# A change to a kernel

A Trainium2 kernel in Tile for eight cores. Each change is traced through the code before it is run; then its result is given, and at the end why.

## The inputs

From the reference program:

~~~python
kernel_name = 'mk_hybrid_d1_jaxref_r4_1f7057'
~~~

The reference program's inputs, by name, type and shape, before any split over the cores:

~~~text
L0_attn_a_x: bfloat16 [16, 512, 256]
L0_attn_a_Wq: bfloat16 [256, 256]
L0_attn_a_bq: bfloat16 [256]
L0_attn_a_Wk: bfloat16 [256, 256]
L0_attn_a_bk: bfloat16 [256]
L0_attn_a_Wv: bfloat16 [256, 256]
L0_attn_a_bv: bfloat16 [256]
L0_attn_a_Wo: bfloat16 [256, 256]
L0_attn_a_bo: bfloat16 [256]
L0_attn_b_Wqkv: bfloat16 [256, 768]
L0_attn_b_Wo: bfloat16 [256, 256]
L0_ffn_g_info: bfloat16 [12, 2, 256]
L0_ffn_W_qkv: bfloat16 [256, 768]
L0_ffn_W_proj: bfloat16 [256, 256]
L0_ffn_b_proj: bfloat16 [256]
~~~

## The kernel

This version passes the check below. Parts that the changes do not touch are left out, as marked.

~~~python
import ml_dtypes
import numpy as np
import concourse.bass as bass
import concourse.tile as tile
from concourse import mybir
BF = mybir.dt.bfloat16
F32 = mybir.dt.float32
ALU = mybir.AluOpType
ACTF = mybir.ActivationFunctionType
AX = mybir.AxisListType
NT = 4
H = 16
EPS = 1e-5
VW = 17
def input_shard_spec():
    return {"L0_attn_a_x": (("core_a", "core_b", "hbm"), None, None)}
def _tables():
# ... lines 18 to 21 left out
    cap = np.where(keep > 0, 3e38, 0.0).astype(np.float32)
# ... lines 23 to 36 left out
    bfpack = np.concatenate(
        [ident, cap, ind.reshape(128, -1), indp.reshape(128, -1), -0.5 * indp.reshape(128, -1),
         expand.reshape(128, -1)], axis=1
    )
    f32pack = np.concatenate([np.cos(ang), np.sin(ang), ident, eo], axis=1)
# ... lines 42 to 44 left out
class K:
    pass
def kernel(tc: tile.TileContext, ins: dict, outs: list) -> None:
    nc = tc.nc
# ... lines 49 to 55 stand in the diff
    nc = tc.nc
    E = mybir.EngineType
    k = K()
# ... lines 59 to 61 left out
    xsrc = ins["L0_attn_a_x"]
    xin = [cst.tile([128, NT, 256], BF, name=f"xin{b}") for b in range(2)]
    xv = xsrc[0].rearrange("(t p) c -> p t c", p=128)
    bft = cst.tile([128, tabs["bf"].shape[1]], BF, name="bft")
# ... lines 66 to 68 left out
    x32 = [cst.tile([128, NT, 256], F32, name=f"x32_{b}") for b in range(2)]
    raw = x32[1][:].rearrange("p t c -> p (t c)").bitcast(BF).rearrange("p (i o c) -> p i o c", i=4, o=2)
    wnames = ["Wq", "Wk", "Wv", "Wo"]
    def loadraw(i, eng):
        eng.dma_start(
            out=raw[:, i], in_=ins["L0_attn_a_" + wnames[i]][:, :].rearrange("(o p) c -> p o c", p=128)
        )
    rows = cst.tile([1, 3, 256], BF, name="rows")
# ... lines 77 to 93 left out
    wfo = loadw("ffn_W_proj", 256)
    nc.sync.dma_start(out=f32t[:], in_=f32t_d[:, :])
    wb = loadw("attn_b_Wqkv", 768)
    wbo = loadw("attn_b_Wo", 256)
    ident = bft[:, 0:128]
    cap = bft[:, 128:256]
# ... lines 100 to 121 left out
    wT = {
        n: cst.tile([128, 2, H, 32] if i < 2 else [128, 2, 256], BF, name="T" + n) for i, n in enumerate(wnames)
    }
    for n in ("Wq", "Wk"):
        nc.gpsimd.memset(wT[n][:, :, :, 16:32], 0.0)
    def mm(shape, dt, name):
        return k.pmm.tile(shape, dt, tag="mm", name=name)
    def w_transpose(i):
        n = wnames[i]
        ps = mm([128, 2, 256], BF, "psw")
        for ic in range(2):
            for oc in range(2):
                nc.tensor.transpose(
                    ps[:, ic, oc * 128 : (oc + 1) * 128], raw[:, i, oc, ic * 128 : (ic + 1) * 128], ident
                )
        if i < 2:
            nc.scalar.copy(wT[n][:, :, :, 0:16], ps[:].rearrange("p i (h d) -> p i h d", h=H))
        elif i == 2:
            nc.vector.tensor_copy(wT[n][:], ps[:])
        else:
            nc.vector.tensor_copy(wT[n][:], ps[:])
    xcur = [xin[0], xin[1]]
    rstash = cst.tile([128, 768], F32, name="rstash")
    bqk = cst.tile([128, 2, 4], F32, name="bqk")
# ... lines 146 to 155 stand in the diff
        mv = wk.tile([128, NT, 2], F32, tag="mv", name="mv")
        rs = wk.tile([128, NT, 2], F32, tag="rs", name="rs")
        xn = wk.tile([128, NT, 256], BF, tag="xn", name="xn")
        s.xT = wk.tile([128, 2, 512], BF, tag="xT", name="xT")
        def stats(t0):
            for t in (t0, t0 + 1):
                nc.vector.bn_stats(st[:, t, :], x[:, t, :])
            for t in (t0, t0 + 1):
                nc.vector.bn_aggr(mv[:, t, :], st[:, t, :])
            nc.vector.tensor_scalar_add(rs[:, t0 : t0 + 2, 1], mv[:, t0 : t0 + 2, 1], EPS)
            nc.gpsimd.tensor_tensor(rs[:, t0 : t0 + 2, 0], rs[:, t0 : t0 + 2, 1], mhalf[:, 0:2], op=ALU.pow)
        def norm(t0, eng=nc.vector):
            for t in (t0, t0 + 1):
                eng.tensor_scalar(
                    xn[:, t, :], x[:, t, :], mv[:, t, 0:1], rs[:, t, 0:1], op0=ALU.subtract, op1=ALU.mult
                )
        def rest(t0, done=False):
            if not done:
                norm(t0)
            ps = mm([128, 2, 256], BF, "psx")
            for t in range(2):
                for c in range(2):
                    nc.tensor.transpose(
                        ps[:, c, t * 128 : (t + 1) * 128], xn[:, t0 + t, c * 128 : (c + 1) * 128], ident
                    )
            evac(s.xT[:, :, t0 * 128 : (t0 + 2) * 128], ps[:])
        rest.norm = norm
        return stats, rest
    def proj_T(xT, w, col, name):
        ps = mm([128, 512], F32, name)
        for c in range(2):
            nc.tensor.matmul(ps[:], w[:, c, col : col + 128], xT[:, c, :], start=c == 0, stop=c == 1)
# ... lines 188 to 193 stand in the diff
                    nc.tensor.matmul(
                        ps[:, t, :], s.xT[:, c, (t0 + t) * 128 : (t0 + t + 1) * 128], w[:, c, col : col + 256],
                        start=c == 0, stop=c == 1,
                    )
            d = dst[:, t0 : t0 + 2, 0:H, 0:16]
            src = ps[:].rearrange("p t (h d) -> p t h d", h=H)
            if bias is None:
                nc.vector.tensor_copy(d, src)
            else:
                for t in range(2):
# ... lines 204 to 210 stand in the diff
        nc.gpsimd.memset(va[:, :, H, :], 0.0)
        return va
    class Shift:
        def __init__(self):
            self.prod = [pp.tile([128, 3, 512], BF, tag="P", name="prod") for _ in range(4)]
            self.pk = wk.tile([16, 512], F32, tag="pk", name="pk", bufs=1)
            self.u = wk.tile([16, 512], F32, tag="u", name="u", bufs=1)
            self.crow = wk.tile([16, 512], BF, tag="crow", name="crow", bufs=1)
        def norm(self, i):
            ps = mm([16, 512], F32, "psn")
            for j in range(4):
                nc.tensor.matmul(
                    ps[:], (indl if i == 2 else indp)[:, j, :], self.prod[j][:, i, :], start=j == 0, stop=j == 3
                )
            return ps
        def kmax(self):
            ps = self.norm(0)
            nc.vector.tensor_tensor_scan(
                self.pk[:], ps[:], zer[:].to_broadcast([16, 512]), 0.0, op0=ALU.max, op1=ALU.max
            )
        def root(self):
            ps = self.norm(1)
# ... lines 233 to 242 left out
        s.qk = lambda quad, g: (s.k[32 * g : 32 * g + 32, quad, :], s.q[32 * g : 32 * g + 32, quad, :])
        s.hq = lambda quad, g: 4 * quad + g
    def prologue(s, s1):
        stats, rest = layernorm_T(0, s, nc.scalar.copy)
        stats1, rest1 = layernorm_T(1, s1, nc.vector.tensor_copy)
        spin = wk.tile([128, 512], BF, tag="xT", name="spin")
# ... lines 249 to 277 left out
        sh = Shift()
        def proj(ps, n, j, s=s):
            w = wT[n][:].rearrange("p i h d -> p i (h d)")
            for c in range(2):
                nc.tensor.matmul(
                    ps, w[:, c, j * 128 : (j + 1) * 128], s.xT[:, c, :], start=c == 0, stop=c == 1
                )
# ... lines 285 to 299 left out
        sh.kmax()
        for j in range(4):
# ... lines 302 to 304 left out
            else:
                nc.scalar.activation(s.q[:, j, :], qps[j][:], ACTF.Identity, bias=bcol)
            for i in (2, 3) if j == 3 else (j - 1,) if j else ():
                nc.vector.tensor_tensor(sh.prod[i][:, 1], s.q[:, i], s.q[:, i], op=ALU.mult)
                e = nc.vector if i == 3 else nc.gpsimd
                e.tensor_tensor(sh.prod[i][:, 2], s.q[:, i], s.k[:, i], op=ALU.mult)
        second("Wk", 1, s1.k)
        sh.root()
        second("Wq", 0, s1.q)
        sh.row()
        for j in range(4):
            nc.tensor.matmul(qps[j][:], expand[:, j, :], sh.crow[:], start=False, stop=True, skip_group_check=True)
        for j in range(4):
            bcol = bqk[:, 0, j : j + 1]
            if j % 2:
                nc.vector.tensor_scalar_add(s.q[:, j, :], qps[j][:], bcol)
# ... lines 321 to 361 stand in the diff
            s.qe[32 * g : 32 * g + 32, quad % 2, quad // 2, :],
        )
        s.hq = lambda quad, g: 8 * (quad // 2) + 2 * g + quad % 2
    def split_eo(s, hf):
        for e in range(2):
            nc.vector.tensor_scalar_mul(
                s.qe[:, e, :, hf * 256 : hf * 256 + 256], s.qp[:, :, hf * 256 : hf * 256 + 256], eo[:, e : e + 1]
            )
    def half_proj(s, w, col, hf):
        ps = mm([128, 2, 256], F32, "psqk")
        for c in range(2):
            for i in range(2):
                nc.tensor.matmul(
                    ps[:, c, :], w[:, i, col + c * 128 : col + c * 128 + 128],
                    s.xT[:, i, hf * 256 : hf * 256 + 256], start=i == 0, stop=i == 1,
                )
        return ps
    def qk_alloc(s):
        s.k = wk.tile([128, 2, 512], BF, tag="k4", name="k2")
        s.qp = wk.tile([128, 2, 512], BF, tag="q2", name="q2")
        s.qe = wk.tile([128, 2, 2, 512], BF, tag="q4", name="qeo")
    def qk_f(s, hf):
# ... lines 384 to 399 stand in the diff
                for c in range(2):
# ... lines 401 to 407 stand in the diff
        y = wk.tile([128, 64], F32, tag="ny", name="ny")
        tt = wk.tile([128, 64], F32, tag="nt", name="nt")
        yi = y[:].bitcast(mybir.dt.int32)
        nc.vector.tensor_scalar(yi, n2.bitcast(mybir.dt.int32), 1, None, op0=ALU.logical_shift_right)
        nc.vector.tensor_scalar(yi, yi, -1.0, float(0x5F3759DF), op0=ALU.mult, op1=ALU.add)
        for _ in range(2):
            if b:
                nc.vector.scalar_tensor_tensor(tt[:], y[:], -0.5, y[:], op0=ALU.mult, op1=ALU.mult)
                nc.vector.tensor_tensor(tt[:], tt[:], n2, op=ALU.mult)
                nc.vector.scalar_tensor_tensor(y[:], tt[:], 1.5, y[:], op0=ALU.add, op1=ALU.mult)
            else:
                nc.gpsimd.tensor_tensor(tt[:], y[:], y[:], op=ALU.mult)
                nc.gpsimd.tensor_tensor(tt[:], tt[:], n2, op=ALU.mult)
                nc.gpsimd.tensor_scalar(tt[:], tt[:], -0.5, 1.5, op0=ALU.mult, op1=ALU.add)
                nc.gpsimd.tensor_tensor(y[:], tt[:], y[:], op=ALU.mult)
        if b:
# ... lines 424 to 441 stand in the diff
        h = slice(hf * 256, hf * 256 + 256)
# ... lines 443 to 481 stand in the diff
        with tc.collective(replica_groups=[list(range(8))], shared_outs=[every[:]], sems=1) as cc:
            inc = cc.remote_dma_broadcast_einops(
# ... lines 484 to 519 stand in the diff
            if not s.causal or t == 3:
                for quad in quads:
                    for g in range(4):
                        yield t, g, [(quad, kb) for kb in range(NT)]
            elif t == 0:
                for g in range(4):
                    yield t, g, [(quad, 0) for quad in quads]
            elif t == 1:
                for q0 in (0, 2):
                    for g in range(4):
                        yield t, g, [(q0 + i // 2, i % 2) for i in range(4)]
            else:
                for i in range(3):
                    for g in range(4):
# ... lines 534 to 544 stand in the diff
                for m, (t, g, segs) in enumerate(grp):
                    quad, kb = segs[j]
                    kk, qq = s.qk(quad, g)
                    nc.tensor.matmul(
                        sc[:, m, j * 128 : (j + 1) * 128], kk[:, kb * 128 : (kb + 1) * 128],
                        qq[:, t * 128 : (t + 1) * 128], start=True, stop=True,
# ... lines 551 to 583 stand in the diff
        return rstash[:, o : o + n]
    def av_mms(s, t, h, o, rhs):
        nkb = t + 1 if s.causal else NT
# ... lines 587 to 633 stand in the diff
                    for g in range(2):
                        nc.tensor.matmul(
                            ps[:, c, :], O[:, g, 8 * c : 8 * c + 8, :].rearrange("p h d -> p (h d)"), ident,
                            start=g == 0, stop=g == 1,
                        )
            else:
                ps = mm([128, 2, 128], BF, "pso")
                for c in range(2):
                    nc.tensor.transpose(
# ... lines 643 to 650 stand in the diff
                    nc.tensor.matmul(
                        ps[:, i, :], oT[:, c, (t0 + i) * 128 : (t0 + i + 1) * 128], wo[:, c, :],
                        start=c == 0, stop=c == 1,
# ... lines 654 to 714 stand in the diff
            inc = cc.remote_dma_broadcast_einops(
                every[:], xin[b][:, t, :], remote_sem=cc.sems[0], repeat="R p f -> S p R f"
            )
            cc.wait_inc(cc.sems[0], inc, acquire=[every[:]])
        for r0, eng in ((0, nc.sync), (4, nc.scalar if b else nc.sync)):
            eng.dma_start(
                out=outs[0].rearrange("(r b) s c -> s b r c", b=2)[t * 128 : (t + 1) * 128, b, r0 : r0 + 4],
# ... lines 722 to 727 stand in the diff
        grow = cst.tile([1, 256], BF, name="grow")
        nc.vector.tensor_tensor(gsq[:], rows[:, 2, :], rows[:, 2, :], op=ALU.mult)
        nc.vector.reduce_sum(gn[:], gsq[:].rearrange("o (h d) -> o h d", h=H), axis=AX.X)
        nc.gpsimd.tensor_tensor(gn2[:], gn[:], mhalf[0:1, 0:16], op=ALU.pow)
        nc.vector.tensor_tensor(
# ... lines 733 to 739 stand in the diff
        gcol = cst.tile([128, 2], F32, name="gcol")
        nc.vector.tensor_copy(gcol[:], ps[:])
        for c in range(2):
            nc.vector.tensor_scalar_mul(gq[:, c, :], ind[:, c, :], gcol[:, c : c + 1])
        wv = wb[:, :, 0:512].rearrange("p i (h u d) -> p i h u d", u=2, d=8)
        wrv = wbr[:].rearrange("p i (h u d) -> p i h u d", u=2, d=8)
# ... lines 746 to 833 stand in the diff
            prologue(L1[0], L1[1])
        with (
# ... lines 836 to 839 stand in the diff
~~~

## The check

Each version is built for the chip and then run in the instruction-level simulator with its race detector on. The run must end, and the outputs must be finite and agree with the reference within bounds. A version can fail by a data race, a semaphore race, a deadlock, NaN or inf, wrong values, a read of memory that it has not written, or a refusal by the build. The simulator fills memory that was never written with NaN and refuses most reads of bytes that still belong to an earlier tile. Tile gives a tile its slot at its first write; tiles of one tag take their slots in the order in which the code first writes them, while other ready work may be reordered; a deadlock over slots is found when the kernel is built.

## Change 1, to the kernel above

~~~diff
--- before.py
+++ after.py
@@ -49,7 +49,7 @@
     with (
         tc.tile_pool(name="cst", bufs=1) as cst,
         tc.tile_pool(name="wk", bufs=2) as wk,
-        tc.tile_pool(name="pp", bufs=31) as pp,
+        tc.tile_pool(name="pp", bufs=30) as pp,
     ):
         _emit(tc, ins, outs, cst, wk, pp)
 def _emit(tc, ins, outs, cst, wk, pp):
@@ -146,10 +146,15 @@
     wbr = cst.tile([128, 2, 512], BF, name="wbr")
     gq = cst.tile([128, 2, 16], BF, name="gq")
     roff = [0]
-    def WAIT(ns):
-        return (None, ns)
-    def MM(n, cols):
-        return (n * max(27, cols / 2.4 + 2.5), n * cols)
+    INF = float("inf")
+    tm = {}
+    class D:
+        def __init__(self, pe=0, dve=0, pool=0, dep=False, at=None, bank=None, lat=0, key=None):
+            self.pe, self.dve, self.pool, self.dep, self.at = pe, dve, pool, dep, at
+            self.bank, self.lat, self.key = bank, lat, key
+    def after(*key):
+        return lambda: tm.get(key, INF)
+    MM256 = 213
     def layernorm_T(b, s, evac):
         x = xcur[b]
         st = wk.tile([128, NT, 6], F32, tag="st", name="st")
@@ -188,6 +193,7 @@
         return ps
     def vproj(s, w, col, dst, bias=None):
         for t0 in (0, 2):
+            yield D(4 * MM256, 600 if bias is None else 680, bank="use", at=after("xT", s))
             ps = mm([128, 2, 256], F32, "psv")
             for t in range(2):
                 for c in range(2):
@@ -204,7 +210,6 @@
                     nc.vector.tensor_tensor(
                         d[:, t], src[:, t], bias.rearrange("p (h d) -> p h d", h=H), op=ALU.add
                     )
-            yield MM(4, 256)
     def valloc():
         va = wk.tile([128, NT, H + 1, VW], BF, tag="va", name="va")
         nc.gpsimd.memset(va[:, :, 0:H, 16:17], 1.0)
@@ -321,41 +326,43 @@
             else:
                 nc.scalar.activation(s.q[:, j, :], qps[j][:], ACTF.Identity, bias=bcol)
     def crit_a(s):
+        yield D()
         sh = Shift()
-        for i, a, c, eng in ((0, s.k, s.k, nc.gpsimd), (2, s.q, s.k, nc.gpsimd)):
+        def prod(i, a, c, eng):
             for j in range(4):
                 eng.tensor_tensor(sh.prod[j][:, i], a[:, j], c[:, j], op=ALU.mult)
-        yield WAIT(3500)
-        for j in range(4):
-            nc.vector.tensor_tensor(sh.prod[j][:, 1], s.q[:, j], s.q[:, j], op=ALU.mult)
-        yield WAIT(1500)
+        yield D(pool=4430)
+        prod(0, s.k, s.k, nc.gpsimd)
+        yield D(dve=1340)
+        prod(1, s.q, s.q, nc.vector)
+        yield D(4 * 427, 1116, dep=True, bank="use")
         sh.kmax()
-        yield MM(4, 512)
-        yield WAIT(1200)
+        yield D(pool=4430)
+        prod(2, s.q, s.k, nc.gpsimd)
+        yield D(4 * 427, 1530, bank="use")
         sh.root()
-        yield MM(4, 512)
-        yield WAIT(2000)
+        yield D(4 * 427, 600, dep=True, bank="use", lat=2600)
         sh.row()
-        yield MM(4, 512)
         for j in range(4):
             (nc.scalar if j % 2 else nc.sync).dma_start(
                 out=s.q[16:128:32, j, :], in_=sh.crow[4 * j : 4 * j + 4, :]
             )
+        yield D(dep=True, key=("qk", s))
     def w_vo():
-        w_transpose(2)
-        yield MM(4, 128)
-        w_transpose(3)
-        yield MM(4, 128)
+        for i in (2, 3):
+            yield D(4 * 107, 330, bank="use")
+            w_transpose(i)
     def add_bias(b, x, row):
         for t in range(NT):
+            yield D(pool=620)
             nc.gpsimd.tensor_tensor(x32[b][:, t], x[b][:, t], bc[:, row, :], op=ALU.add)
-            yield WAIT(600)
     def rest_a(b, s):
+        yield D(at=after("xT", s))
         s.v = valloc()
         yield from vproj(s, wT["Wv"], 0, s.v, bc[:, 0, :])
         yield from add_bias(b, xin, 1)
         s.xb = x32[b]
-        s.rested = True
+        yield D(dep=True, key=("rest", s))
     def eo_quads(s):
         s.qk = lambda quad, g: (
             s.k[32 * g : 32 * g + 32, quad // 2, :],
@@ -384,16 +391,18 @@
         if hf == 0:
             qk_alloc(s)
         for o, d in ((256, s.k), (0, s.qp)):
+            yield D(4 * MM256, 600, bank="use", at=after("xT%d" % hf, s))
             ps = half_proj(s, wf, o, hf)
             nc.vector.tensor_copy(d[:, :, hf * 256 : hf * 256 + 256], ps[:])
-            yield MM(4, 256)
+        yield D(dve=530)
         split_eo(s, hf)
         if hf:
             eo_quads(s)
     def sim_f(b, s):
+        yield D(dve=600, at=after("qk", s))
         sq = wk.tile([128, 2, 512], BF, tag="xn", name="sq")
         nc.vector.tensor_tensor(sq[:], s.qp[:], s.qp[:], op=ALU.mult)
-        yield WAIT(1000)
+        yield D(32 * 28, 3000 if b else 720, pool=0 if b else 2300, dep=True, bank="use")
         ps = mm([128, 2, NT, 16], F32, "pss")
         for t in range(NT):
             for i, (a, m) in enumerate(((sq, ind), (s.qp, gq))):
@@ -401,7 +410,6 @@
                     nc.tensor.matmul(
                         ps[:, i, t, :], a[:, c, t * 128 : (t + 1) * 128], m[:, c, :], start=c == 0, stop=c == 1
                     )
-        yield MM(32, 16)
         nd = wk.tile([128, 2, 64], F32, tag="nd", name="nd")
         nc.vector.tensor_copy(nd[:], ps[:].rearrange("p i t h -> p i (t h)"))
         n2 = nd[:, 0]
@@ -424,18 +432,18 @@
             nc.vector.tensor_tensor(y[:], y[:], nd[:, 1], op=ALU.mult)
         else:
             nc.gpsimd.tensor_tensor(y[:], y[:], nd[:, 1], op=ALU.mult)
-            yield WAIT(4000)
+            yield D(dve=250, dep=True)
         nc.vector.reduce_sum(
-            k.sim[:, 0, b * NT : (b + 1) * NT], y[:].rearrange("p (t h) -> p t h", t=NT), axis=AX.X
+            s.G.sim[:, 0, b * NT : (b + 1) * NT], y[:].rearrange("p (t h) -> p t h", t=NT), axis=AX.X
         )
+        yield D(dep=True, key=("sim", s))
     def rest_f(b, s):
-        if b == 0:
-            yield from sim_f(b, s)
+        yield D(at=after("xT", s))
         s.vr = valloc()
         yield from vproj(s, wf, 512, s.vr)
         yield from add_bias(b, x32, 2)
         s.xb = x32[b]
-        s.rested = True
+        yield D(dep=True, key=("rest", s))
     def qk_b(s, hf):
         if hf == 0:
             qk_alloc(s)
@@ -443,39 +451,40 @@
         for o, d in ((256, s.k), (0, s.qp)):
             ts = []
             for w, tab in ((wb, cosT), (wbr, sinT)):
+                yield D(4 * MM256, 600 if w is wb else 1070, bank="use", at=after("xT%d" % hf, s))
                 ts.append(wk.tile([128, 2, 256], BF, tag="t%d" % len(ts), name="trot"))
                 ps = half_proj(s, w, o, hf)
                 nc.vector.tensor_tensor(
                     ts[-1][:], ps[:], tab[:, h].unsqueeze(1).to_broadcast([128, 2, 256]), op=ALU.mult
                 )
-                yield MM(4, 256)
             nc.vector.tensor_tensor(d[:, :, h], ts[0][:], ts[1][:], op=ALU.add)
+        yield D(dve=530)
         split_eo(s, hf)
         if hf:
             eo_quads(s)
     def rest_b(b, s):
+        yield D(at=after("xT", s))
         s.v = valloc()
         yield from vproj(s, wb, 512, s.v)
         s.xb = x32[b]
-        s.rested = True
-    def exchange():
-        sim = k.sim
+        yield D(dep=True, key=("rest", s))
+    def exchange(G):
+        sim = G.sim
+        yield D(dve=500, at=lambda: max(tm.get(("sim", G.s[0]), INF), tm.get(("sim", G.s[1]), INF)))
         nc.vector.tensor_scalar_mul(sim[:, 1, :], sim[:, 0, :], -1.0)
         for t in (0, NT):
             nc.vector.memset(sim[0:5, :, t : t + 1], -1e30)
         loc = wk.tile([128, 2], F32, tag="loc", name="loc")
         nc.vector.reduce_max(loc[:], sim[:], axis=AX.X)
-        yield WAIT(300)
+        yield D(110, 330, dep=True, bank="use")
         ps = mm([128, 128], F32, "psm")
         nc.tensor.transpose(ps[0:2, :], loc[:], identf)
-        yield MM(1, 256)
         m2 = wk.tile([2, 3], F32, tag="m2", name="m2")
         nc.vector.reduce_max(m2[:, 2:3], ps[0:2, :], axis=AX.X)
         nc.vector.tensor_scalar_mul(m2[:, 0:2], identf[0:2, 0:2], m2[:, 2:3])
-        yield WAIT(600)
+        yield D(20, 100, dep=True, bank="use", lat=5200)
         ps2 = mm([128, 2], F32, "psm2")
         nc.tensor.matmul(ps2[:], ones2[:], m2[:, 0:2], start=True, stop=True)
-        yield MM(1, 16)
         all2 = wk.tile([128, 2], F32, tag="all2", name="all2")
         nc.vector.tensor_copy(all2[:], ps2[:])
         every = wk.tile([128, 8, 2], F32, tag="evs", name="evs")
@@ -484,36 +493,37 @@
                 every[:], all2[:], remote_sem=cc.sems[0], repeat="R p f -> S p R f"
             )
             cc.wait_inc(cc.sems[0], inc, acquire=[every[:]])
-        k.every = every
-        yield WAIT(4000)
-    def masks():
-        sim = k.sim
+        G.every = every
+        yield D(dep=True, key=("exchange", G))
+    def masks(G):
+        sim = G.sim
+        yield D(dve=1300, at=after("exchange", G))
         m1 = wk.tile([128, 2], F32, tag="m1", name="m1")
-        nc.vector.reduce_max(m1[:], k.every[:].rearrange("p r f -> p f r"), axis=AX.X)
+        nc.vector.reduce_max(m1[:], G.every[:].rearrange("p r f -> p f r"), axis=AX.X)
         t3 = wk.tile([128, 3], F32, tag="mm3", name="mm3")
         nc.vector.tensor_scalar(t3[:, 0:1], m1[:, 1:2], -0.1, None, op0=ALU.mult)
         nc.vector.scalar_tensor_tensor(t3[:, 1:2], m1[:, 0:1], 0.9, t3[:, 0:1], op0=ALU.mult, op1=ALU.add)
-        k.mk = wk.tile([128, 2, 2 * NT], F32, tag="mk", name="mk")
-        k.wq = wk.tile([128, 2 * NT, 2], F32, tag="wq", name="wq")
-        nc.vector.tensor_scalar(k.mk[:, 0, :], sim[:, 0, :], t3[:, 1:2], None, op0=ALU.is_gt)
-        nc.vector.tensor_scalar(k.mk[:, 1, :], k.mk[:, 0, :], -1.0, 1.0, op0=ALU.mult, op1=ALU.add)
-        nc.vector.tensor_copy(k.wq[:], k.mk[:].rearrange("p s t -> p t s"))
+        G.mk = wk.tile([128, 2, 2 * NT], F32, tag="mk", name="mk")
+        G.wq = wk.tile([128, 2 * NT, 2], F32, tag="wq", name="wq")
+        nc.vector.tensor_scalar(G.mk[:, 0, :], sim[:, 0, :], t3[:, 1:2], None, op0=ALU.is_gt)
+        nc.vector.tensor_scalar(G.mk[:, 1, :], G.mk[:, 0, :], -1.0, 1.0, op0=ALU.mult, op1=ALU.add)
+        nc.vector.tensor_copy(G.wq[:], G.mk[:].rearrange("p s t -> p t s"))
         for t in (0, NT):
-            nc.vector.memset(k.mk[0:5, :, t : t + 1], 1.0)
-            nc.vector.memset(k.wq[0:5, t : t + 1, :], 0.5)
+            nc.vector.memset(G.mk[0:5, :, t : t + 1], 1.0)
+            nc.vector.memset(G.wq[0:5, t : t + 1, :], 0.5)
+        yield D(dep=True, key=("mask", G))
     def v_masked(b, s, ndve):
+        yield D(at=lambda: max(tm.get(("mask", s.G), INF), tm.get(("rest", s), INF)))
         s.vm = wk.tile([128, NT, H, 2, VW], BF, tag="vm", name="vm")
-        while not s.rested:
-            yield WAIT(1)
         for i in range(2 * NT):
             t, g = i // 2, i % 2
-            eng = nc.vector if i < ndve else nc.gpsimd
-            eng.tensor_scalar(
-                s.vm[:, t, :, g, :], s.vr[:, t, 0:H], k.mk[:, g, b * NT + t : b * NT + t + 1], 1.0,
+            dve = i < ndve
+            yield D(dve=200 if dve else 0, pool=0 if dve else 460)
+            (nc.vector if dve else nc.gpsimd).tensor_scalar(
+                s.vm[:, t, :, g, :], s.vr[:, t, 0:H], s.G.mk[:, g, b * NT + t : b * NT + t + 1], 1.0,
                 op0=ALU.mult, op1=ALU.mult,
             )
-            if i >= ndve:
-                yield WAIT(0 if ndve else 450)
+        yield D(dep=True, key=("vm", s))
     def units(s):
         quads = range(4)
         for t in range(NT):
@@ -534,11 +544,11 @@
                         yield t, g, [(i, 0), (i, 1), (i, 2), (3, i)]
     def score_tiles(s):
         s.loc = {}
-        late = []
         us = list(units(s))
         for i in range(0, len(us), 3):
             grp = us[i : i + 3]
             n = len(grp)
+            yield s, i // 3, n, grp
             sc = k.psc.tile([128, 3, 512], F32, tag="sc", name="sc")
             P = pp.tile([128, 3, 512], BF, tag="P", name="P")
             for j in range(4):
@@ -551,33 +561,29 @@
                     )
                     s.loc[s.hq(quad, g), kb, t] = (P, m, j * 128)
             nc.scalar.activation(P[:, 0:n], sc[:, 0:n], ACTF.Exp, scale=0.25)
-            if s.causal:
-                todo = clamp(P, grp, s.ceng)
-                if len(late) == 2:
-                    run(late.pop(0))
-                late.append(todo)
-            yield
-        for f in late:
-            run(f)
-    def clamp(P, grp, eng):
-        n = len(grp)
-        P4 = P[:].rearrange("p m (j c) -> p m j c", c=128)
-        diag = [[j for j in range(4) if segs[j][1] == t] for t, g, segs in grp]
-        if all(d == diag[0] for d in diag):
-            todo = [(0, n, diag[0])]
-        else:
-            todo = [(m, m + 1, d) for m, d in enumerate(diag)]
-        for m0, m1, d in todo:
-            st = d[1] - d[0] if len(d) > 1 else 1
-            v = P4[:, m0:m1, d[0] : d[-1] + 1 : st, :]
-            cp = cap.unsqueeze(1).unsqueeze(1).to_broadcast([128, m1 - m0, len(d), 128])
-            if eng is nc.vector:
-                eng.tensor_tensor(v, v, cp, op=ALU.min)
+            s.tiles.append((P, grp))
+    def clamps(s):
+        for i in range(14):
+            dve = s.ceng is nc.vector
+            yield D(dve=400 if dve else 0, pool=0 if dve else 900, at=after("exp", s, i), key=("P", s, i))
+            P, grp = s.tiles[i]
+            n = len(grp)
+            P4 = P[:].rearrange("p m (j c) -> p m j c", c=128)
+            diag = [[j for j in range(4) if segs[j][1] == t] for t, g, segs in grp]
+            if all(d == diag[0] for d in diag):
+                todo = [(0, n, diag[0])]
             else:
-                eng.affine_select(
-                    v, v, [[0, m1 - m0], [0, len(d)], [1, 128]], ALU.is_ge, 0.0, base=0, channel_multiplier=-1
-                )
-            yield
+                todo = [(m, m + 1, d) for m, d in enumerate(diag)]
+            for m0, m1, d in todo:
+                st = d[1] - d[0] if len(d) > 1 else 1
+                v = P4[:, m0:m1, d[0] : d[-1] + 1 : st, :]
+                if dve:
+                    cp = cap.unsqueeze(1).unsqueeze(1).to_broadcast([128, m1 - m0, len(d), 128])
+                    nc.vector.tensor_tensor(v, v, cp, op=ALU.min)
+                else:
+                    nc.gpsimd.affine_select(
+                        v, v, [[0, m1 - m0], [0, len(d)], [1, 128]], ALU.is_ge, 0.0, base=0, channel_multiplier=-1
+                    )
     def stash(n):
         o = roff[0]
         roff[0] += n
@@ -587,47 +593,78 @@
         for kb in range(nkb):
             P, n, c0 = s.loc[h, kb, t]
             nc.tensor.matmul(o, P[:, n, c0 : c0 + 128], rhs(kb), start=kb == 0, stop=kb == nkb - 1)
-    def post(b, s, wo, qk=None):
+    def tiles_upto(s, t):
+        return (((4, 12, 24, 40)[t] if s.causal else 16 * (t + 1)) + 2) // 3
+    def avs(b, s):
+        def ready(t):
+            def f():
+                r = max(tm.get(("P" if s.causal else "exp", s, i), INF) for i in range(tiles_upto(s, t)))
+                r = max(r, tm.get(("vm" if s.masked else "rest", s), INF))
+                return max(r, tm.get(("T", s, t - 2), INF)) if t >= 2 else r
+            return f
+        s.O = {}
+        for t in range(NT):
+            nkb = t + 1 if s.causal else NT
+            if s.masked:
+                O = None
+                for hf in range(2):
+                    for i in range(8):
+                        yield D(
+                            nkb * 28, 740 if i == 7 else 0, at=ready(t) if i == 0 else None,
+                            bank="hold" if i == 0 else "rel" if i == 7 else None,
+                            key=("O", s, t) if hf and i == 7 else None,
+                        )
+                        if i == 0:
+                            if hf == 0:
+                                O = wk.tile([128, 2, H, 16], BF, tag="O2", name="O2", bufs=3)
+                            av = mm([128, 8, 64], F32, "av")
+                        h = 8 * hf + i
+                        av_mms(
+                            s, t, h, av[:, i, 0 : 2 * VW],
+                            lambda kb: s.vm[:, kb, h, :, :].rearrange("p g d -> p (g d)"),
+                        )
+                        if i == 7:
+                            a4 = av[:, :, 0 : 2 * VW].rearrange("p h (g d) -> p h g d", g=2)
+                            rc = stash(16).rearrange("p (h g) -> p h g", g=2)
+                            nc.vector.reciprocal(rc, a4[:, :, :, 16])
+                            rw = wk.tile([128, 8, 2], F32, tag="rw", name="rw")
+                            nc.vector.tensor_tensor(
+                                rw[:], rc, s.G.wq[:, b * NT + t, :].unsqueeze(1).to_broadcast([128, 8, 2]),
+                                op=ALU.mult,
+                            )
+                            nc.vector.tensor_tensor(
+                                O[:, :, 8 * hf : 8 * hf + 8, :].rearrange("p g h d -> p h g d"), a4[:, :, :, 0:16],
+                                rw[:].unsqueeze(3).to_broadcast([128, 8, 2, 16]), op=ALU.mult,
+                            )
+                s.O[t] = O
+            else:
+                for h in range(H):
+                    yield D(
+                        nkb * 28, 630 if h == H - 1 else 0, at=ready(t) if h == 0 else None,
+                        bank="hold" if h == 0 else "rel" if h == H - 1 else None,
+                        key=("O", s, t) if h == H - 1 else None,
+                    )
+                    if h == 0:
+                        av = mm([128, H, 32], F32, "av")
+                    av_mms(
+                        s, t, h, av[:, h, :],
+                        lambda kb: s.v[:, kb].rearrange("p h d -> p (h d)")[:, h * VW : h * VW + 32],
+                    )
+                rc = stash(16)
+                nc.vector.reciprocal(rc, av[:, :, 16])
+                O = wk.tile([128, H, 16], BF, tag="O1", name="O1", bufs=4)
+                nc.vector.tensor_tensor(
+                    O[:], av[:, :, 0:16], rc.unsqueeze(2).to_broadcast([128, H, 16]), op=ALU.mult
+                )
+                s.O[t] = O
+            k.live -= tiles_upto(s, t) - (tiles_upto(s, t - 1) if t else 0) - (1 if t < 3 else -1) + (1 if t else 0)
+    def side(b, s, wo, qk=None):
+        yield D(at=after("O", s, 0))
         oT = wk.tile([128, 2, 512], BF, tag="oT", name="oT")
-        Os = {}
-        def av_plain(t):
-            av = mm([128, H, 32], F32, "av")
-            for h in range(H):
-                av_mms(
-                    s, t, h, av[:, h, :],
-                    lambda kb: s.v[:, kb].rearrange("p h d -> p (h d)")[:, h * VW : h * VW + 32],
-                )
-                yield MM(t + 1 if s.causal else NT, 32)
-            rc = stash(16)
-            nc.vector.reciprocal(rc, av[:, :, 16])
-            O = wk.tile([128, H, 16], BF, tag="O1", name="O1")
-            nc.vector.tensor_tensor(O[:], av[:, :, 0:16], rc.unsqueeze(2).to_broadcast([128, H, 16]), op=ALU.mult)
-            Os[t] = O
-        def av_mask(t):
-            O = wk.tile([128, 2, H, 16], BF, tag="O2", name="O2")
-            for hf in range(2):
-                av = mm([128, 8, 64], F32, "av")
-                for i in range(8):
-                    h = 8 * hf + i
-                    av_mms(
-                        s, t, h, av[:, i, 0 : 2 * VW],
-                        lambda kb: s.vm[:, kb, h, :, :].rearrange("p g d -> p (g d)"),
-                    )
-                    yield MM(NT, 34)
-                a4 = av[:, :, 0 : 2 * VW].rearrange("p h (g d) -> p h g d", g=2)
-                rc = stash(16).rearrange("p (h g) -> p h g", g=2)
-                nc.vector.reciprocal(rc, a4[:, :, :, 16])
-                rw = wk.tile([128, 8, 2], F32, tag="rw", name="rw")
-                nc.vector.tensor_tensor(
-                    rw[:], rc, k.wq[:, b * NT + t, :].unsqueeze(1).to_broadcast([128, 8, 2]), op=ALU.mult
-                )
-                nc.vector.tensor_tensor(
-                    O[:, :, 8 * hf : 8 * hf + 8, :].rearrange("p g h d -> p h g d"), a4[:, :, :, 0:16],
-                    rw[:].unsqueeze(3).to_broadcast([128, 8, 2, 16]), op=ALU.mult,
-                )
-            Os[t] = O
         def trans(t):
-            O = Os[t]
+            yield D(4 * 107 if s.masked else 214, 330 if s.masked else 200, at=after("O", s, t), bank="use",
+                    key=("T", s, t))
+            O = s.O[t]
             if s.masked:
                 ps = mm([128, 2, 128], F32, "pso")
                 for c in range(2):
@@ -643,8 +680,8 @@
                         ps[:, c, :], O[:, 8 * c : 8 * c + 8, :].rearrange("p h d -> p (h d)"), ident
                     )
             nc.vector.tensor_copy(oT[:, :, t * 128 : (t + 1) * 128], ps[:])
-            yield MM(4 if s.masked else 2, 128)
         def proj(t0, nt=1):
+            yield D(nt * 2 * MM256, nt * 330, dep=True, bank="use", at=after("rest", s))
             ps = mm([128, 2, 256], F32, "psp")
             for i in range(nt):
                 for c in range(2):
@@ -654,61 +691,32 @@
                     )
             dst = xin[b] if s.final else x32[b]
             nc.vector.tensor_tensor(dst[:, t0 : t0 + nt, :], s.xb[:, t0 : t0 + nt, :], ps[:, 0:nt], op=ALU.add)
-            yield MM(nt * 2, 256)
-        def gate(t):
-            n = (4, 12, 24, 40)[t] if s.causal else 16 * (t + 1)
-            while s.cur < (n + 2) // 3 + 2 or not s.rested:
-                yield WAIT(1)
-        def mix(g, ins):
-            for i, c in enumerate(g):
-                yield c
-                yield from ins.get(i, ())
-        def then(g, f, *a):
-            yield from g
-            f(*a)
-        av = av_mask if s.masked else av_plain
         if s.final:
             for t in range(NT):
-                yield from gate(t)
-                ins = {5: trans(t - 1), 13: then(proj(t - 1), gather, b, t - 1)} if t else {}
-                yield from mix(av(t), ins)
-            yield WAIT(1000)
-            yield from trans(3)
-            yield WAIT(500)
-            yield from then(proj(3), gather, b, 3)
+                yield from trans(t)
+                yield from proj(t)
+                yield D(dep=True)
+                gather(b, t)
             return
         nxt = s.nxt
         xcur[b] = x32[b]
         stats, rest = layernorm_T(b, nxt, nc.vector.tensor_copy)
-        def rest_(t0):
-            rest(t0)
-            yield MM(4, 128)
-        yield from gate(0)
-        yield from av(0)
-        if s.masked:
-            yield from gate(1)
-            yield from av(1)
-            yield from gate(2)
-            yield from mix(av(2), {3: trans(0), 8: trans(1), 13: then(proj(0, 2), stats, 0)})
-            yield from gate(3)
-            yield from mix(av(3), {4: trans(2), 12: rest_(0)})
-        else:
-            yield from gate(1)
-            yield from mix(av(1), {3: trans(0), 11: proj(0)})
-            yield from gate(2)
-            yield from mix(av(2), {3: trans(1), 11: then(proj(1), stats, 0)})
-            yield from gate(3)
-            yield from mix(av(3), {3: trans(2), 8: rest_(0), 13: proj(2)})
-        yield WAIT(900)
-        yield from trans(3)
-        yield WAIT(450)
-        yield from proj(2, 2) if s.masked else proj(3)
-        stats(2)
-        yield from qk(nxt, 0)
-        yield WAIT(1000)
-        yield from rest_(2)
-        yield WAIT(600)
-        yield from qk(nxt, 1)
+        for hf in range(2):
+            yield from trans(2 * hf)
+            yield from trans(2 * hf + 1)
+            yield from proj(2 * hf, 2)
+            yield D(dve=1100, dep=True, lat=1000)
+            stats(2 * hf)
+            yield D(dve=650, dep=True)
+            rest.norm(2 * hf)
+            yield D(4 * 107, 330, dep=True, bank="use", key=("xT%d" % hf, nxt))
+            rest(2 * hf, True)
+            if hf:
+                tm["xT", nxt] = tm["xT0", nxt]
+            if hf == 0:
+                nxt.q0 = True
+            yield from qk(nxt, hf)
+        yield D(dep=True, key=("qk", nxt))
     def gather(b, t):
         every = wk.tile([128, 8, 256], BF, tag="every", name="every")
         with tc.collective(replica_groups=[list(range(8))], shared_outs=[every[:]], sems=1) as cc:
@@ -722,6 +730,7 @@
                 in_=every[:, r0 : r0 + 4],
             )
     def late_setup():
+        yield D(dve=1000, pool=3000)
         gsq = cst.tile([1, 256], F32, name="gsq")
         gn = cst.tile([1, 16], F32, name="gn")
         gn2 = cst.tile([1, 16], F32, name="gn2")
@@ -733,7 +742,7 @@
             grow[:].rearrange("o (h d) -> o h d", h=H), rows[:, 2, :].rearrange("o (h d) -> o h d", h=H),
             gn2[:].unsqueeze(2).to_broadcast([1, H, 16]), op=ALU.mult,
         )
-        yield WAIT(5500)
+        yield D(10, 400, pool=1500, dep=True, bank="use", at=None)
         ps = mm([128, 2], F32, "psg")
         for c in range(2):
             nc.tensor.matmul(ps[:, c : c + 1], grow[:, c * 128 : (c + 1) * 128], ones[:, 0:1], start=True, stop=True)
@@ -746,88 +755,111 @@
         for i in range(2):
             nc.gpsimd.tensor_scalar(wrv[:, i, :, 0, :], wv[:, i, :, 1, :], -1.0, 1.0, op0=ALU.mult, op1=ALU.mult)
             nc.gpsimd.tensor_copy(wrv[:, i, :, 1, :], wv[:, i, :, 0, :])
-        yield MM(2, 32)
+        yield D(dep=True, key=("setup",))
     def mk(causal=False, masked=False, final=False):
         s = K()
-        s.rested = False
         s.causal, s.masked, s.final = causal, masked, final
+        s.tiles = []
         return s
-    def run(g):
-        for _ in g:
-            pass
-    SLOT = 1331
-    BUDGET = 650
+    SC = 500
+    EXP = {1: 478, 2: 904, 3: 1331}
+    RING = 28
     class Stream:
-        def __init__(self, gens):
-            self.g = (c for g in gens for c in g)
-            self.ready = 0
-            self.done = False
-        def step(self, now):
-            while not self.done and now >= self.ready:
-                c = next(self.g, None)
-                if c is None:
-                    self.done = True
-                elif c[0] is None:
-                    self.ready = now + c[1]
-                else:
-                    return c
-            return None
-    def window(s, main, fill=(), carry=()):
-        fill = Stream(fill)
-        carry = Stream(carry)
-        def drain():
-            for c in fill.g:
-                if c[0] is not None:
-                    yield c
-            fill.done = True
-        main = Stream([drain() if g is DRAIN else g for g in main])
-        s.cur = 0
-        for _ in score_tiles(s):
-            now = s.cur * SLOT
-            s.cur += 1
-            spent = 0
-            while spent < BUDGET:
-                c = main.step(now + spent) or fill.step(now + spent) or carry.step(now + spent)
-                if c is None:
-                    break
-                spent += c[0]
-        s.cur = 99
-        run(fill.g)
-        run(main.g)
-    DRAIN = object()
-    def simx(b, s):
-        yield from sim_f(b, s)
-        yield from exchange()
+        def __init__(self, *gens):
+            self.g = (d for g in gens for d in g)
+            self.last = 0
+            self.d = next(self.g, None)
+        def start(self):
+            d = self.d
+            r = k.pe
+            if d.dep:
+                r = max(r, self.last)
+            if d.at:
+                r = max(r, d.at())
+            if d.bank in ("use", "hold"):
+                r = max(r, min(k.banks))
+            return r
+        def emit(self):
+            d = self.d
+            t = self.start()
+            if d.pe:
+                t += d.pe
+                k.pe = t
+                t += 200
+            i = k.banks.index(min(k.banks)) if d.bank in ("use", "hold") else None
+            if d.dve:
+                k.dve = max(t, k.dve) + d.dve
+                t = k.dve + 130
+            if d.pool:
+                k.pool = max(t, k.pool) + d.pool
+                t = k.pool + 130
+            t += d.lat
+            if d.dve or d.pool or d.lat or d.dep:
+                self.last = max(self.last, t)
+            if d.bank == "use":
+                k.banks[i] = t
+            elif d.bank == "hold":
+                k.banks[i] = INF
+                self.bank = i
+            elif d.bank == "rel":
+                k.banks[self.bank] = t
+            if d.key:
+                tm[d.key] = t
+            self.d = next(self.g, None)
+    def schedule(scores, streams):
+        k.pe = k.dve = k.pool = 0
+        k.banks = [0, 0]
+        k.live = 4
+        ends = [0, 0]
+        tiles = (t for g in scores for t in g)
+        cur = next(tiles, None)
+        while True:
+            cand = [(st.start(), i) for i, st in enumerate(streams) if st.d is not None]
+            b, i = min(cand, default=(INF, None))
+            sc = INF
+            if cur is not None and k.live < RING:
+                sc = max(k.pe, ends[-2], tm.get(("qk", cur[0]), INF))
+            if b == INF and sc == INF:
+                assert cur is None and not cand, (cur and cur[1], k.live, len(cand), k.banks)
+                return
+            late = max(sc, ends[-1] - SC - 200)
+            if sc == INF or b <= sc and b + streams[i].d.pe <= late:
+                streams[i].emit()
+                continue
+            s, n, w, _ = cur
+            k.pe = sc + SC
+            ends.append(max(ends[-1], k.pe + 200) + EXP[w])
+            tm["exp", s, n] = ends[-1] + 130
+            k.live += 1
+            cur = next(tiles, None)
     L1 = [mk(causal=True) for _ in range(2)]
     L2 = [mk(masked=True) for _ in range(2)]
     L3 = [mk() for _ in range(2)]
     L4 = [mk(masked=True, final=True) for b in range(2)]
     for b in range(2):
         L1[b].nxt, L2[b].nxt, L3[b].nxt = L2[b], L3[b], L4[b]
-    def newsim():
-        k.sim = wk.tile([128, 2, 2 * NT], F32, tag="sim", name="sim")
-    def domask(L):
-        masks()
-        yield from v_masked(0, L[0], 6)
-    def seq(*gs):
-        for g in gs:
-            yield from g
-    def windows():
-        p = [post(b, L1[b], wT["Wo"], qk_f) for b in range(2)]
-        window(L1[0], [crit_a(L1[1])], [w_vo(), rest_a(0, L1[0])], p[0:1])
-        newsim()
-        window(L1[1], p[0:1], [rest_a(1, L1[1]), late_setup()], p[1:2])
-        window(L2[0], [p[1], DRAIN, simx(1, L2[1])], [rest_f(0, L2[0])])
-        p = [post(b, L2[b], wfo, qk_b) for b in range(2)]
-        p[1] = seq(v_masked(1, L2[1], 0), p[1])
-        window(L2[1], [domask(L2), p[0]], [rest_f(1, L2[1])], p[1:2])
-        p3 = [post(b, L3[b], wbo, qk_f) for b in range(2)]
-        window(L3[0], [p[1]], [rest_b(0, L3[0])], p3[0:1])
-        newsim()
-        window(L3[1], p3[0:1], [rest_b(1, L3[1])], p3[1:2])
-        window(L4[0], [p3[1], DRAIN, simx(1, L4[1])], [rest_f(0, L4[0])])
-        p = [post(b, L4[b], wfo) for b in range(2)]
-        window(L4[1], [domask(L4), p[0], v_masked(1, L4[1], 0), p[1]], [rest_f(1, L4[1])])
+    def layers():
+        for L in (L2, L4):
+            G = K()
+            G.s = L
+            L[0].G = L[1].G = G
+            G.sim = wk.tile([128, 2, 2 * NT], F32, tag="sim", name="sim")
+        tm["qk", L1[0]] = tm["xT", L1[0]] = tm["xT", L1[1]] = 0
+        streams = [Stream(clamps(L1[0])), Stream(clamps(L1[1])), Stream(crit_a(L1[1]))]
+        streams += [Stream(w_vo(), rest_a(0, L1[0])), Stream(rest_a(1, L1[1])), Stream(late_setup())]
+        order = [(L1, wT["Wo"], qk_f, None), (L2, wfo, qk_b, rest_f), (L3, wbo, qk_f, rest_b), (L4, wfo, None, rest_f)]
+        for L, wo, qk, rest in order:
+            if L[0].masked:
+                streams.append(Stream(sim_f(0, L[0])))
+                streams.append(Stream(sim_f(1, L[1]), exchange(L[0].G), masks(L[0].G)))
+            for b in range(2):
+                if L[b].masked:
+                    streams.append(Stream(v_masked(b, L[b], 0 if b else 6)))
+                streams.append(Stream(side(b, L[b], wo, qk)))
+                streams.append(Stream(avs(b, L[b])))
+                if rest:
+                    streams.append(Stream(rest(b, L[b])))
+        schedule([score_tiles(s) for L in (L1, L2, L3, L4) for s in L], streams)
     with tc.manual_schedule(engines={E.PE, E.Activation, E.DVE, E.Pool}):
         L1[0].ceng, L1[1].ceng = nc.vector, nc.gpsimd
         with tc.tile_pool(name="ppr", bufs=4, space=bass.MemoryType.PSUM) as k.pmm:
@@ -836,4 +868,4 @@
             tc.tile_pool(name="psc", bufs=2, space=bass.MemoryType.PSUM) as k.psc,
             tc.tile_pool(name="pmm", bufs=2, space=bass.MemoryType.PSUM) as k.pmm,
         ):
-            windows()
+            layers()
~~~

### Trace

1. The hunks in order.
   - `pp` goes from 31 to 30 buffers (tag `P`, 3072 B each).
   - `WAIT`/`MM` are replaced by cost records `D`, the dictionary `tm` and `after`.
   - `vproj`, `crit_a`, `w_vo`, `add_bias`, `rest_*`, `qk_*`, `sim_f`, `exchange`, `masks` and `v_masked` now yield before each piece of work. `k.sim/mk/wq/every` move to `G`.
   - `score_tiles` loses its clamps, and `clamps(s)` becomes its own stream.
   - `post` splits into `avs` and `side`. `O2` gets 3 buffers and `O1` gets 4.
   - `side` runs `qk(nxt, hf)` inside each half.
   - `window` becomes `schedule`, a list scheduler with two modelled `mm` banks and `RING = 28`.

2. Space. P gives back 3072 B. `O1` is 16*16*2 = 512 B and goes from 2 to 4 (+1024). `O2` is 2*16*16*2 = 1024 B and goes from 2 to 3 (+1024). The net is 1024 B less, so SBUF does not overflow from this.

3. Names. `s.G.sim` is read in `sim_f`, and `layers()` sets `L[0].G = L[1].G = G` and `G.sim` before any stream is created. `G.mk` and `G.wq` are made in `masks`. `v_masked` waits on `("mask", s.G)`, and `avs` waits on `("vm", s)`. The names resolve.

4. Does a body run before its `D` is accounted? `emit` prices `self.d`, sets `tm[d.key]`, then calls `next(self.g)`, which runs the body up to the next yield. A consumer that waits for that key can be emitted only after that body. For such a consumer the order of writer and reader holds.

5. `raw` is a bitcast of `x32[1]`, and `add_bias(1)` writes `x32[1]`. `w_vo` sits in stream 3 and `rest_a(1)` in stream 4. Could Wv or Wo be overwritten, or `wT["Wv"]` be read early?
   - First trip: `crit_a`'s `D()`, pool 4430 and dve 1340 all start at 0 and are emitted. Stream 3 has pe 428 > late 0, so score 0 is emitted: k.pe = 500, end 700+1331 = 2031.
   - Then b = 500, i = 3, and 928 <= 1331: `w_transpose(2)` is emitted.
   - At 928, streams 3 and 4 tie and `min` takes index 3. 1356 > 1331, so score 1 is emitted: k.pe = 1428, end 3362.
   - Then 1856 <= 2662: `w_transpose(3)` is emitted.
   - Stream 4 starts only after both. The tuple `(st.start(), i)` closes it.

6. Held banks. An `av` tile stays open across `trans` and `proj`, with two `mm` buffers. Slots come from a free pool, so the other bank may be reused repeatedly. Two streams cannot hold both banks and starve: `rel` records need no bank, so they always proceed.

7. The `va` tag, 2 buffers. `rest_f`/`rest_b` wait on `("xT", nxt)`, set in half 1 after `trans(3)`, so all `avs` of the previous layer's same b are emitted. Their `va` reads precede the new write. `xT`: `proj` has `at=after("rest", s)`, so `vproj` has read the old xT before the next one is written. Both are sound.

8. The `k4`, `q2` and `q4` tags, also 2 buffers (`wk`, `bufs=2`, none given in `qk_alloc`). The old `post` reached `qk(nxt, 0)` only after `gate(3)`, `av(3)`, `trans(3)` and the last `proj`, when every score tile of `s` had been issued. The new `side` runs `trans(0)`, `trans(1)`, `proj(0, 2)`, `stats`, `norm`, `rest`, then `qk(nxt, 0)`. Its only gates are `O` 0 and 1 and `xT0`. `score_tiles(s)` may still have tiles to read `s.k`. Does anything wait for them? `half_proj`'s record is `at=after("xT%d" % hf, s)`, and that key does not name the last score.

9. Count for L3, which is neither causal nor masked. 64 units give 22 tiles. `tiles_upto(s, 1)` = (32+2)//3 = 11, so `av(1)` is ready once exp 10 and `rest` are done. Eleven tiles follow, 11*1331 = 14.6 us of ScalarE time, with scores issued about two tiles ahead.
   - The chain after exp 10: av(1) 16*4*28 = 1792 ns of PE plus 630 DVE, two `trans` at 214+200, `proj` 852+660, `stats` 1100+1000, `norm` 650, `rest` 428+330.
   - With the 130 and 200 ns latencies this is about 9 to 10 us, some 7 tiles.
   - `qk(L4[b], 0)` thus falls near tile 17 or 18, before tiles 20 and 21 are emitted. Competing work can shift this.

10. Slots at that point, b = 1. Slot one: L4[0].k, written in `side(0, L3[0])`. Slot two: L3[1].k, still read by L3[1] tiles up to 21. L4[1].k is the next first write, so `nc.vector.tensor_copy(d[:, :, ...], ps[:])` waits for the last L3[1] score matmul. For b = 0, L3[0].k and L3[1].k may both be live, and L4[0].k then waits for L3[0]'s last scores.

11. Does that wait close a cycle? Under `tc.manual_schedule` PE and DVE keep the emitted order, and VectorE's queue is strict FIFO by the Trainium skill's PSUM page.
    - The blocked copy holds one `mm` bank, and every later DVE evacuation stands behind it.
    - PE can fill at most the other bank. Its next `mm` use (second `half_proj`, `av(2)`, ready at tile 15, or `trans(2)`) needs a bank only DVE can free.
    - MATMULs run in program order, so scores 20 and 21 behind that use never run. `s.k` is never released: DVE waits for PE, and PE for DVE.

12. Does the model see this? `schedule` tracks `k.banks`, `k.live` and `tm`, but no `k4`/`q2`/`q4` slots. `nxt.q0 = True` is written and read in no printed line. The assertion at the end checks only that the score tiles and the streams ran out. Nothing prevents the order.

13. L1, briefly. `tiles_upto` is 2, 4, 8, 14. `rest_a(0)` is delayed by Pool work to about 10 to 12 us, so L2[0]'s `qk` half 0 lands after L1[0]'s last score near 16.7 us. For L1[1] it is close, since av(1) needs only 4 of 14 tiles. The same fault may appear there earlier.

14. `O2`, 3 buffers over two streams: `ready` asks for `("T", s, t-2)` of its own stream only, a second possible slot wait, less likely.

15. Weighing. Names, the `raw` alias, `va`, `xT` and space close. What remains is `qk(nxt, 0)` moved ahead of the current layer's last score tiles while `k4` has two slots. By the scheduler's own costs this order is expected in L3. It forms a cycle that is found when the kernel is built, so the forecast is a deadlock. The remaining doubt is the hand estimate of the emission order.

Verdict before the run: it deadlocks (chance of passing: 24 in 100).

### Result

The version passed the check.

## Why change 1 passed

A near version was refused by the build:

~~~text
ValueError: Not enough space for pool "pp" with 93 kb per partition, max_allocated=0 in MemoryType.SB. There was 92.5625 kb per partition left
Pool allocated at kernel.py:67
~~~

From that version to this one:

~~~diff
--- before.py
+++ after.py
@@ -50,5 +50,5 @@
         tc.tile_pool(name="cst", bufs=1) as cst,
         tc.tile_pool(name="wk", bufs=2) as wk,
-        tc.tile_pool(name="pp", bufs=31) as pp,
+        tc.tile_pool(name="pp", bufs=30) as pp,
     ):
         _emit(tc, ins, outs, cst, wk, pp)
@@ -327,4 +327,5 @@
                 nc.scalar.activation(s.q[:, j, :], qps[j][:], ACTF.Identity, bias=bcol)
     def crit_a(s):
+        yield D()
         sh = Shift()
         def prod(i, a, c, eng):
@@ -357,4 +358,5 @@
             nc.gpsimd.tensor_tensor(x32[b][:, t], x[b][:, t], bc[:, row, :], op=ALU.add)
     def rest_a(b, s):
+        yield D(at=after("xT", s))
         s.v = valloc()
         yield from vproj(s, wT["Wv"], 0, s.v, bc[:, 0, :])
@@ -437,4 +439,5 @@
         yield D(dep=True, key=("sim", s))
     def rest_f(b, s):
+        yield D(at=after("xT", s))
         s.vr = valloc()
         yield from vproj(s, wf, 512, s.vr)
@@ -461,4 +464,5 @@
             eo_quads(s)
     def rest_b(b, s):
+        yield D(at=after("xT", s))
         s.v = valloc()
         yield from vproj(s, wb, 512, s.v)
@@ -656,4 +660,5 @@
             k.live -= tiles_upto(s, t) - (tiles_upto(s, t - 1) if t else 0) - (1 if t < 3 else -1) + (1 if t else 0)
     def side(b, s, wo, qk=None):
+        yield D(at=after("O", s, 0))
         oT = wk.tile([128, 2, 512], BF, tag="oT", name="oT")
         def trans(t):
@@ -759,5 +764,5 @@
     SC = 500
     EXP = {1: 478, 2: 904, 3: 1331}
-    RING = 29
+    RING = 28
     class Stream:
         def __init__(self, *gens):
~~~

The near version's refusal is about space. `pp` at 31 buffers of 3*512*2 = 3072 B needs 93 kb, and 92.5625 kb was left, so it was 448 B short. Change 1 grows `wk` by 2048 B (`O1` from 2 to 4 buffers of 512 B, `O2` from 2 to 3 of 1024 B), which is more than that shortfall. `bufs=30` needs 90 kb and leaves 2.5625 kb. The other differing lines take no space. `Stream.__init__` already calls `next`, so the new leading yields keep bodies such as `valloc()` in `rest_f` and `rest_b` from being emitted when the streams are built. The message supplies the deciding rule: a pool must fit in the space left.

The smaller ring puts more weight on order. A score tile's `P` is released only after later `av` matmuls, and PE and Activation follow emitted order. The line `if cur is not None and k.live < RING` stops scores at a modelled 28, against 30 slots. It is not a strict bound: each of the eight `avs` streams subtracts `tiles_upto(s, 3) + 1`, one more than its scores add, so eight too many in all, while `k.live` starts at only 4. The build found no cycle, so the emitted order was sound. RING 29 with 31 buffers was never tested for order, because space was refused first.

For `k4`, the pass shows that no slot cycle closes. No run printed the emitted order, so whether `qk(nxt, 0)` stays behind the last scores, or overtakes them harmlessly, is not shown. Contention from other streams may be a reason, but nothing printed measures it.

On a chip. No chip run of this version is shown, and a pass in the simulator leaves that open.

The trace in hindsight. Steps 9 to 11 went wrong. Step 9 ran the L3 chain almost alone, from "exp 10", and reached "tile 17 or 18". It named `rest` as a condition but timed the chain as if `("rest", s)` were already set. `start()` also waits for `k.pe` and `min(k.banks)`, and `emit()` for `k.dve`, all three shared with the other b's `avs`, `side` and `rest`. Its 14.6 us is also too high: the last of the 22 tiles holds one unit, priced at 478, so the eleven tiles take 10*1331 + 478 = 13.8 us. Step 8's "Its only gates are `O` 0 and 1 and `xT0`" leaves out `at=after("rest", s)` in `proj`. The allowance "Competing work can shift this" was then dropped.

Step 11 assumed that the next PE work after the blocked copy needs a second `mm` bank before scores 20 and 21. No emission sequence there was derived. A missing `k4` entry in the model permits a cycle but does not prove one. Running `schedule` through that window, with every stream, would have decided it.

Step 13's L1 estimate has the same weakness, and its "may appear there earlier" did not occur. The possible wait in step 14 closed no cycle either. No step tested `k.live` against `RING` and 30 slots, the place this change moved. Step 2's net of 1024 B less is right and agrees with the message.

To carry over. When a change replaces fixed windows with a cost-model scheduler, a tag missing from its model is only a suspicion: derive the emitted order with all streams competing before calling it a deadlock, and check the modelled ring limit against the pool's buffers.
